# A change to a kernel

A Trainium2 kernel in raw Bass. Each change is traced through the code before it is run; then its result is given, and at the end why.

## The inputs

The reference program's inputs, by name, type and shape:

~~~text
x: float32 [128, 32, 128]
cond_2048: float32 [128, 256]
L0_cond_W_in: float32 [512, 128]
L0_cond_W_conv: float32 [256, 1, 4]
L0_cond_b_conv: float32 [256]
L0_cond_ln_g: float32 [256]
L0_cond_ln_b: float32 [256]
L0_cond_W_xproj: float32 [48, 256]
L0_cond_W_dt: float32 [16, 16]
L0_cond_b_dt: float32 [16]
L0_cond_A_log: float32 [16]
L0_cond_D: float32 [256]
L0_cond_W_out: float32 [128, 256]
L0_ffn_Wqkv: float32 [6, 128, 3072]
L0_ffn_q_scale: float32 [6, 64]
L0_ffn_k_scale: float32 [6, 64]
L0_ffn_Wo: float32 [6, 1024, 128]
L0_ffn_ln_g: float32 [6, 128]
L0_ffn_ln_b: float32 [6, 128]
L0_ffn_W1: float32 [6, 128, 682]
L0_ffn_b1: float32 [6, 682]
L0_ffn_W2: float32 [6, 341, 128]
L0_ffn_b2: float32 [6, 128]
~~~

## The kernel

This version passes the check below. Parts that the changes do not touch are left out, as marked.

~~~python
from contextlib import ExitStack
import numpy as np
import concourse.bass as bass
from concourse import mybir
F32 = mybir.dt.float32
BF16 = mybir.dt.bfloat16
F32R = mybir.dt.float32r
ALU = mybir.AluOpType
ACT = mybir.ActivationFunctionType
AX = mybir.AxisListType
P = 128
# ... lines 12 to 18 stand in the diff
HID = 341
QK_SCALE = 8.0
TOKENS = B * S
TILE_B = P // S
GT = 4
GTOK = GT * P
TILES = TOKENS // P
GROUPS = TILES // GT
NG = DEPTH * GROUPS
NT = NG * GT
HP = HEADS // 2
HBLK = [(0, 128), (128, 128), (256, HID - 256)]
LN_EPS = 1e-5
NORM_SHIFT = 20
NEG = -1e30
ROT_OPS = 6
FFN_DMAS = 10
EXP_LN = "natural_log_exp_and_others"
def wait_for(eng, sem, count):
    if isinstance(count, int) and count <= 0:
        return
    eng.wait_ge(sem, count)
def cond_block(nc, d, res):
    with ExitStack() as ctx:
        def sb(name, shape, dt=F32):
            return ctx.enter_context(nc.sbuf_tensor(name, shape, dt))
        def pb(name, shape):
            return ctx.enter_context(nc.psum_tensor(name, shape, F32))
        def sem(name):
            return ctx.enter_context(nc.semaphore(name))
        ident = sb("c_ident", [P, P])
        win = sb("c_win", [P, 4, DM])
        winT = sb("c_winT", [DM, 4, P])
        wtap = sb("c_wtap", [DM, TAPS, DI])
        wconv = sb("c_wconv", [P, DI, TAPS])
        wx = sb("c_wx", [NPROJ, DI])
        wxdt = sb("c_wxdt", [DS, DI])
        wdtT = sb("c_wdtT", [DS, DS])
        proj_w = sb("c_proj_w", [P, 2, NPROJ])
        wout = sb("c_wout", [DM, DI])
        woutT = sb("c_woutT", [P, 2, DM])
        bconv = sb("c_bconv", [P, DI])
        lng = sb("c_lng", [P, DI])
        lnb = sb("c_lnb", [P, DI])
        dskip = sb("c_dskip", [P, DI])
        bdt = sb("c_bdt", [P, DS])
        alog = sb("c_alog", [P, DS])
        neg_a = sb("c_neg_a", [P, DS])
        temb = sb("c_temb", [P, DI])
        tap_bias = sb("c_tap_bias", [P, TAPS, DI])
        tap_tmp = sb("c_tap_tmp", [P, DI])
        x_ring = sb("c_x_ring", [P, 4, DM])
        xT_ring = sb("c_xT_ring", [DM, 4, P])
        xn = sb("c_xn", [P, S, DI])
        gate = sb("c_gate", [P, S, DI])
        pre = sb("c_pre", [P, 2, DI])
# ... lines 75 to 79 left out
        u = sb("c_u", [P, 2, DS, DI])
# ... lines 81 to 83 left out
        pconv = pb("c_pconv", [P, 512])
        pgate = pb("c_pgate", [P, 512])
        ptr = pb("c_ptr", [P, 512])
# ... lines 87 to 114 left out
        with nc.Block() as block:
            @block.sync
            def _(sp):
                sp.dma_start(ident[:], d["ident"]).then_inc(w_in_loaded, 16)
                sp.dma_start(win[:], d["W_in"].rearrange("(r p) m -> p r m", p=P)).then_inc(w_in_loaded, 16)
                sp.dma_start(wx[:], d["W_xproj"]).then_inc(w_in_loaded, 16)
                sp.dma_start(wout[:], d["W_out"]).then_inc(w_in_loaded, 16)
                sp.dma_start(wxdt[:], d["W_xproj"][2 * DS:NPROJ, :]).then_inc(w_in_loaded, 16)
                sp.dma_start(wdtT[:], d["W_dt"].rearrange("d e -> e d")).then_inc(w_in_loaded, 16)
                for k in range(4):
                    sp.dma_start(x_ring[:, k, :], d["x"][:, k, :]).then_inc(x_loaded[k], 16)
                with sp.Fori(1, S // 4) as i:
                    for k in range(4):
                        sp.wait_ge(x_transposed, i * 4 + k - 3)
                        sp.dma_start(x_ring[:, k, :], d["x"][:, bass.ds(i * 4 + k, 1), :]
                                     .rearrange("b o m -> b (o m)")).then_inc(x_loaded[k], 16)
            @block.gpsimd
            def _(pool):
                pool.memset(eps_c[:], LN_EPS).then_inc(consts, 1)
                pool.memset(xT_ring[:], 0.0).then_inc(consts, 1)
                row = lambda name: d[name].rearrange("(o n) -> o n", o=1)
                pool.dma_start(wconv[:].rearrange("p c k -> p (c k)"),
                               d["W_conv"].rearrange("(o c) i k -> o (c i k)", o=1)
                               .to_broadcast([P, DI * TAPS])).then_inc(small_loaded, 16)
                for tile, name, n in ((bconv, "b_conv", DI), (lng, "ln_g", DI), (lnb, "ln_b", DI), (dskip, "D", DI),
                                      (bdt, "b_dt", DS), (alog, "A_log", DS)):
                    pool.dma_start(tile[:], row(name).to_broadcast([P, n])).then_inc(small_loaded, 16)
                pool.dma_start(temb[:], d["cond"]).then_inc(small_loaded, 16)
                with pool.Fori(0, S // NB) as b:
                    pool.wait_ge(scaled_done, b + 1)
                    x_b = xn[:, bass.ds(b * NB, NB), :]
                    pool.tensor_tensor(x_b, x_b, lnb[:].unsqueeze(1).to_broadcast([P, NB, DI]), ALU.add)\
                        .then_inc(shifted, 1)
            @block.tensor
            def _(pe):
                pe.wait_ge(w_in_loaded, 6 * 16)
                for r in range(4):
                    last = pe.transpose(ptr[:, r * P:(r + 1) * P], win[:, r, :], ident[:])
                last.then_inc(set_up, 1)
                for f in range(2):
                    pe.transpose(pconv[:, f * P:(f + 1) * P], wout[:, f * P:(f + 1) * P], ident[:])
                    last = pe.transpose(pconv[:, 256 + f * NPROJ:256 + (f + 1) * NPROJ], wx[:, f * P:(f + 1) * P],
                                        ident[0:NPROJ, 0:NPROJ])
                last.then_inc(set_up, 1)
                for f in range(2):
                    last = pe.matmul(pgate[:, f * DS:(f + 1) * DS], wxdt[:, f * P:(f + 1) * P], wdtT[:],
                                     start=True, stop=True)
                last.then_inc(set_up, 1)
                pe.wait_ge(set_up_used, 4)
                pe.wait_ge(taps_ready, TAPS)
                def transpose_x(t, k):
                    if isinstance(t, int) and t >= S:
                        return
                    pe.wait_ge(x_loaded[k], (t // 4 + 1) * 16)
                    wait_for(pe, xT_ready, t)
                    pe.transpose(ptr[:, 0:P], x_ring[:, k, :], ident[:]).then_inc(x_transposed, 1)
                def step(t, k, more):
                    pe.wait_ge(xT_ready, t + 1)
                    wait_for(pe, pre_ready, t)
                    for tap in range(TAPS):
                        one = pe.matmul(pconv[:, 0:DI], xT_ring[:, (k + 1 + tap) % 4, :], wtap[:, tap, :],
                                        start=(tap == 0), stop=(tap == TAPS - 1))
                        if tap == 0:
                            one.then_inc(oldest_read, 1)
                    one.then_inc(conv_done, 1)
                    if more:
                        transpose_x(t + 1, (k + 1) % 4)
                    wait_for(pe, gate_ready, t)
                    pe.matmul(pgate[:, 0:DI], xT_ring[:, k, :], winT[:, 2:4, :], start=True, stop=True)\
                        .then_inc(gate_done, 1)
                transpose_x(0, 0)
                for t in range(4):
                    step(t, t, True)
                with pe.Fori(1, S // 4 - 1) as i:
                    for k in range(4):
                        step(i * 4 + k, k, True)
                for t in range(S - 4, S):
                    step(t, t % 4, t + 1 < S)
            @block.scalar
            def _(act):
                act.wait_ge(set_up, 1)
                act.copy(winT[:].rearrange("m r p -> m (r p)"), ptr[:]).then_inc(set_up_used, 1)
                act.wait_ge(set_up, 2)
                act.copy(woutT[:].rearrange("p f m -> p (f m)"), pconv[:, 0:2 * P]).then_inc(set_up_used, 1)
                act.copy(proj_w[:, :, 0:2 * DS],
                         pconv[:, 256:256 + 2 * NPROJ].rearrange("p (f n) -> p f n", f=2)[:, :, 0:2 * DS])\
                    .then_inc(set_up_used, 1)
                act.wait_ge(set_up, 3)
                act.copy(proj_w[:, :, 2 * DS:NPROJ], pgate[:, 0:2 * DS].rearrange("p (f n) -> p f n", f=2))\
                    .then_inc(set_up_used, 1)
                def xT_copy(t, k):
                    act.wait_ge(x_transposed, t + 1)
                    wait_for(act, oldest_read, t)
                    if not isinstance(t, int) or t >= 4:
                        wait_for(act, gate_done, t - 3)
                    act.copy(xT_ring[:, k, :], ptr[:, 0:P]).then_inc(xT_ready, 1)
                def step(t, k, more):
# ... lines 212 to 214 left out
                    act.activation(xn[:, bass.ds(t, 1), :].rearrange("p o c -> p (o c)"), pre[:, k % 2, :], ACT.Silu)\
                        .then_inc(silu_done, 1)
                    act.wait_ge(gate_done, t + 1)
                    act.activation(gate[:, bass.ds(t, 1), :].rearrange("p o c -> p (o c)"), pgate[:, 0:DI], ACT.Silu)\
# ... lines 219 to 232 left out
                act.activation(rstd[:], ln_tmp[:], ACT.Exp, scale=-0.5).then_inc(rstd_ready, 1)
                def square(b, k):
                    act.wait_ge(shifted, b + 1)
                    wait_for(act, sums_done, b - 1)
                    act.activation(sqs[:, k, :, :], xn[:, bass.ds(b * NB, NB), :], ACT.Square).then_inc(sq_done, 1)
# ... lines 238 to 245 left out
                act.activation(nrm[:], ln_tmp[:], ACT.Exp, scale=0.5).then_inc(nrm_ready, 1)
                act.activation(neg_a[:], alog[:], ACT.Tanh).then_inc(nrm_ready, 1)
            @block.vector
            def _(dve):
                dve.wait_ge(small_loaded, 8 * 16)
                dve.wait_ge(set_up_used, 1)
                for k in range(TAPS):
                    dve.tensor_tensor(wtap[:, k, :], winT[:, 0:2, :].rearrange("m r p -> m (r p)"), wconv[:, :, k],
                                      ALU.mult).then_inc(taps_ready, 1)
                done = 0
                for t in range(TAPS):
                    dve.tensor_tensor(tap_tmp[:], temb[:], wconv[:, :, TAPS - 1 - t], ALU.mult).then_inc(chain, 1)
                    done += 1
                    dve.wait_ge(chain, done)
                    dve.tensor_tensor(tap_bias[:, t, :], tap_tmp[:], bconv[:] if t == 0 else tap_bias[:, t - 1, :],
                                      ALU.add).then_inc(chain, 1)
                    done += 1
                    dve.wait_ge(chain, done)
                def statistics(t, k):
                    dve.wait_ge(silu_done, t + 1)
                    wait_for(dve, aggr_done, t - 1)
                    dve.bn_stats(stats[:, k % 2, :], xn[:, bass.ds(t, 1), :].rearrange("p o c -> p (o c)"))\
                        .then_inc(stats_done, 1)
                    dve.wait_ge(stats_done, t + 1)
                    if not isinstance(t, int) or t:
# ... lines 271 to 276 left out
                def step(t, k):
                    dve.wait_ge(conv_done, t + 1)
                    wait_for(dve, silu_done, t - 1)
                    bias = tap_bias[:, min(t, TAPS - 1) if isinstance(t, int) else TAPS - 1, :]
                    dve.tensor_tensor(pre[:, k % 2, :], pconv[:, 0:DI], bias, ALU.add).then_inc(pre_ready, 1)
# ... lines 282 to 288 left out
                        statistics(i * 4 + k - 1, (k - 1) % 4)
                statistics(S - 1, (S - 1) % 4)
                keep(S - 1, (S - 1) % 4)
                dve.wait_ge(rstd_ready, 1)
                def scaled(b):
                    for q in range(NB):
                        t = b * NB + q
                        x_t = xn[:, bass.ds(t, 1), :].rearrange("p o c -> p (o c)")
                        dve.tensor_scalar(x_t, x_t, mv[:, bass.ds(t, 1), 0], rstd[:, bass.ds(t, 1)],
                                          ALU.subtract, ALU.mult).then_inc(centred, 1)
                    dve.wait_ge(centred, NB * b + NB)
                    x_b = xn[:, bass.ds(b * NB, NB), :]
                    dve.tensor_tensor(x_b, x_b, lng[:].unsqueeze(1).to_broadcast([P, NB, DI]), ALU.mult)\
                        .then_inc(scaled_done, 1)
                def summed(b, k):
                    dve.wait_ge(sq_done, b + 1)
                    dve.reduce_sum(nrm[:, bass.ds(b * NB, NB)], sqs[:, k, :, :], AX.X).then_inc(sums_done, 1)
                scaled(0)
                scaled(1)
                with dve.Fori(1, S // NB // 2) as i:
                    for k in range(2):
                        scaled(i * 2 + k)
                        summed(i * 2 + k - 2, k)
                for k in range(2):
                    summed(S // NB - 2 + k, k)
                dve.wait_ge(sums_done, S // NB)
                dve.tensor_scalar(nrm[:], nrm[:], 1e-19, 1.0, ALU.max, ALU.min).then_inc(norm_clamped, 1)
# ... lines 316 to 326 stand in the diff
    bd = sb("s_bd", [P, 2, DS])
    cm = sb("s_cm", [P, 2, DS])
# ... lines 329 to 348 stand in the diff
    live = lambda t: not isinstance(t, int) or 0 <= t < S
    def turns(eng, turn):
        for t in range(-2, 4):
            turn(t, t % 2)
        with eng.Fori(2, S // 2 - 1) as i:
            for k in range(2):
                turn(i * 2 + k, k)
        for t in range(S - 2, S + 2):
            turn(t, t % 2)
# ... lines 358 to 368 stand in the diff
                wait_for(pe, proj_read, 2 * t)
                wait_for(pe, dt_pre, t)
                for f in range(2):
                    last = pe.matmul(pproj[:, 0:NPROJ], xnT[:, f, :], proj_w[:, f, :], start=(f == 0), stop=(f == 1))
# ... lines 373 to 383 stand in the diff
                wait_for(pe, zT_copied, t)
                for f in range(2):
                    last = pe.transpose(pzT[:, f * P:(f + 1) * P], z[:, k, f * P:(f + 1) * P], ident[:])
                last.then_inc(zT_done, 1)
            def output(t):
                pe.wait_ge(zT_copied, t + 1)
                wait_for(pe, res_written, t)
                for f in range(2):
                    last = pe.matmul(pout[:, 0:P], woutT[:, f, :], zT[:, f, :], start=(f == 0), stop=(f == 1))
# ... lines 393 to 399 stand in the diff
                    project(t + 2)
                if live(t - 2):
                    output(t - 2)
                if live(t):
                    y_product(t, k)
            turns(pe, turn)
        @block.scalar
        def _(act):
# ... lines 408 to 423 stand in the diff
                    act.copy(zT[:].rearrange("p f b -> p (f b)"), pzT[:, 0:2 * P]).then_inc(zT_copied, 1)
# ... lines 425 to 440 stand in the diff
                    wait_for(pool, y_done, t - 1)
                    side = h[:, k, 0:PS, :]
# ... lines 443 to 506 stand in the diff
                    gated(t - 1, 1 - k)
            dve.memset(h[:, 1, :, :], 0.0).then_inc(zeroed, 1)
            dve.wait_ge(zeroed, 1)
            turns(dve, turn)
def stack(nc, d, res):
    with ExitStack() as ctx:
        def sb(name, shape, dt=F32):
            return ctx.enter_context(nc.sbuf_tensor(name, shape, dt))
        def pb(name, shape):
            return ctx.enter_context(nc.psum_tensor(name, shape, F32))
        def sem(name):
            return ctx.enter_context(nc.semaphore(name))
        ident = sb("ident_sb", [P, P])
        ident_b = sb("ident_b", [P, P], BF16)
        center = sb("center_sb", [P, P])
        mean = sb("mean_sb", [P, P])
        mask_f = sb("mask_f", [P, HEADS * S])
        mask_b = sb("mask_b", [P, HEADS * S], BF16)
        rot_const = sb("rot_const", [P, 4, DH])
        eps_c = sb("eps_c", [P, 1])
        norm_c = sb("norm_c", [P, 1])
        w_raw = sb("w_raw", [DM, 3 * INNER])
        w_hi = sb("w_hi", [DM, 3 * INNER], F32R)
        w_lo = sb("w_lo", [DM, 3 * INNER], F32R)
        wo = sb("wo", [P, HP, DM])
        w1 = sb("w1", [DM, 2 * HID])
        w2 = sb("w2", [P, 3, DM])
# ... lines 534 to 561 left out
        pa = [pb(f"pa{k}", [P, INNER]) for k in range(2)]
        px = pb("px", [P, INNER])
        ps = pb("ps", [P, HEADS * S])
        pg = pb("pg", [P, GTOK])
        names = """const_loaded mask_ready zeroed wqkv_loaded wo_loaded ffn_loaded
# ... lines 567 to 571 left out
            gate_done gate_out gelu_done a_done h_ready w2_done res_ready""".split()
# ... lines 573 to 594 left out
        class Live:
            def __init__(self, i, j):
                k = i if isinstance(i, int) else 2
                n = k * GT + j
                last = NG if isinstance(i, int) else NG + 9
                nt = last * GT
# ... lines 601 to 603 left out
                self.prev = 1 <= k <= last
                self.prev2 = 2 <= k <= last + 1
        with nc.Block() as block:
            @block.sync
            def _(sp):
                for dst, name in ((ident, "ident"), (center, "center"), (mean, "mean"), (mask_f, "mask")):
                    sp.dma_start(dst[:], d[name]).then_inc(s["const_loaded"], 16)
                sp.dma_start(rot_const[:].rearrange("p a e -> p (a e)"), d["rot"]).then_inc(s["const_loaded"], 16)
                def of(name, l):
                    ap = d[name][bass.ds(l, 1)]
                    return ap.rearrange("o a b -> (o a) b") if len(ap.shape) == 3 else ap
                def load_qkv(l):
                    sp.dma_start(w_raw[:], of("Wqkv", l)).then_inc(s["wqkv_loaded"], 16)
                def load_scales(l):
                    for c, name in enumerate(("q_scale", "k_scale")):
                        sp.dma_start(qk_scale[:, c, :], of(name, l).to_broadcast([P, DH]))\
                            .then_inc(s["qk_scale_loaded"], 16)
                def load_wo(l):
                    sp.dma_start(wo[:], of("Wo", l).rearrange("(h p) m -> p h m", p=P)).then_inc(s["wo_loaded"], 16)
                def load_ffn(l):
                    sp.dma_start(w1[:], of("W1", l)).then_inc(s["ffn_loaded"], 16)
                    w2_l, b1_l = of("W2", l), of("b1", l)
                    two = 2 * P
                    sp.dma_start(w2[:, 0:2, :], w2_l[0:two, :].rearrange("(h p) m -> p h m", p=P))\
                        .then_inc(s["ffn_loaded"], 16)
                    sp.dma_start(w2[0:HID - two, 2, :], w2_l[two:HID, :]).then_inc(s["ffn_loaded"], 16)
                    for c in range(2):
                        at = c * HID
                        sp.dma_start(b1[:, c, 0:2], b1_l[:, at:at + two].rearrange("o (h p) -> p (o h)", p=P))\
                            .then_inc(s["ffn_loaded"], 16)
                        sp.dma_start(b1[0:HID - two, c, 2:3], b1_l[:, at + two:at + HID].rearrange("o p -> p o"))\
                            .then_inc(s["ffn_loaded"], 16)
                    for c, name in enumerate(("ffn_ln_g", "ffn_ln_b", "b2")):
                        sp.dma_start(ln_par[:, c:c + 1], of(name, l).rearrange("o p -> p o"))\
                            .then_inc(s["ffn_loaded"], 16)
                load_qkv(0)
                load_scales(0)
                load_wo(0)
                load_ffn(0)
                def next_layer(l):
                    sp.wait_ge(s["wo_done"], l * GROUPS)
                    load_wo(l)
                    sp.wait_ge(s["res_ready"], l * GROUPS + GROUPS)
                    load_ffn(l)
                with sp.Fori(1, DEPTH) as l:
                    sp.wait_ge(s["w_lo_ready"], 3 * l)
                    load_qkv(l)
                    sp.wait_ge(s["rot_ready"], ROT_OPS * l)
                    load_scales(l)
                    next_layer(l)
            @block.tensor
            def _(pe):
                def qkv(i, j):
# ... lines 657 to 659 left out
                    for c, full, free in ((0, "q_full", ("norm_k", n)), (1, "k_full", ("v_out", n)),
# ... lines 661 to 664 left out
                        for half in range(2):
                            at = slice(c * INNER + half * 512, c * INNER + half * 512 + 512)
                            for k, (x, w) in enumerate(((xs_hi, w_hi), (xs_hi, w_lo), (xs_lo, w_hi))):
                                last = pe.matmul(pa[(u + c) % 2][:, half * 512:half * 512 + 512], x[:, j % 2, :],
                                                 w[:, at], start=(k == 0), stop=(k == 2))
                        last.then_inc(s[full], 1)
                        yield
                def transposes(n, c, ready, free, done):
                    pe.wait_ge(s[ready], n + 1)
                    wait_for(pe, s[free[0]], free[1])
                    for hp in range(HP):
                        last = pe.transpose(px[:, hp * P:(hp + 1) * P], qk_r[:, c, hp * P:(hp + 1) * P], ident[:])
                    last.then_inc(s[done], 1)
                def scores(n):
# ... lines 679 to 682 left out
                    for hp in range(HP):
                        for b in range(TILE_B):
                            rows = slice(b * S, (b + 1) * S)
                            last = pe.matmul(ps[rows, hp * 2 * S:(hp + 1) * 2 * S], qT[:, hp, rows],
                                             kT[:, hp, b, :, :].rearrange("p h j -> p (h j)"), start=False, stop=True,
                                             skip_group_check=True)
                    last.then_inc(s["scores_done"], 1)
                def weigh_values(n, j, scored):
# ... lines 691 to 696 left out
                    for h in range(HEADS):
                        at = (h % 2) * DH
                        last = pe.matmul(px[at:at + DH, (h // 2) * P:(h // 2 + 1) * P],
                                         v[:, (j - 2) % GT, h * DH:(h + 1) * DH], pT[:, h, :], start=True, stop=True,
                                         skip_group_check=True)
                    last.then_inc(s["pv_done"], 1)
                def project_out(g, lo, hi):
# ... lines 704 to 707 left out
                    for hp in range(lo, hi):
                        heads_out = oT[:, bass.ds(g % 2, 1), hp, :, :].rearrange("p o t n -> p (o t n)")
                        last = pe.matmul(pg[:], wo[:, hp, :], heads_out,
                                         start=(hp == 0), stop=(hp == HP - 1))
                    if hi == HP:
                        last.then_inc(s["wo_done"], 1)
# ... lines 714 to 720 left out
                def gate_block(g, k):
# ... lines 722 to 726 left out
                    at, m = HBLK[k]
                    pe.matmul(pg[0:m, :], w1[:, HID + at:HID + at + m], fn[:], start=True, stop=True)\
                        .then_inc(s["gate_done"], 1)
                def a_block(g, k):
                    if k == 0:
                        pe.wait_ge(s["gate_out"], 3 * g + 3)
                    else:
                        pe.wait_ge(s["h_ready"], 3 * g + k)
                    at, m = HBLK[k]
                    pe.matmul(pg[0:m, :], w1[:, at:at + m], fn[:], start=True, stop=True).then_inc(s["a_done"], 1)
                def down(g):
                    pe.wait_ge(s["h_ready"], 3 * g + 3)
                    for k, (at, m) in enumerate(HBLK):
                        last = pe.matmul(pg[:], w2[0:m, k, :], gt[0:m, k, :], start=(k == 0), stop=(k == 2))
                    last.then_inc(s["w2_done"], 1)
# ... lines 742 to 787 left out
                pe.wait_ge(s["zeroed"], 8)
                group_steps(pe, body, lambda l: None)
            @block.scalar
            def _(act):
# ... lines 792 to 806 left out
                def shift_hi(n, k):
                    at = bass.ds((n % TILES) * P, P)
# ... lines 809 to 811 left out
                    act.copy(xs_hi[0:64, k, :], res[0:64, at]).then_inc(s["xs_hi_ready"], 1)
                    late(act.copy, xs_hi[64:P, k, :], res[64:P, at]).then_inc(s["xs_hi_ready"], 1)
                def new_layer(l):
# ... lines 815 to 817 left out
                    for c in range(3):
                        at = slice(c * INNER, (c + 1) * INNER)
                        act.copy(w_hi[:, at], w_raw[:, at]).then_inc(s["w_hi_ready"], 1)
                def body(i):
                    for j in range(GT):
# ... lines 823 to 838 left out
                        if live.prev2 and j == 0:
# ... lines 840 to 842 left out
                            act.activation(frs[:], frs[:], ACT.Exp, scale=-0.5).then_inc(s["frs_ready"], 1)
# ... lines 844 to 866 left out
                        if live.prev and j == 3:
                            at = (i - 1) % GROUPS * GTOK
                            act.wait_ge(s["res_attn"], i)
                            act.copy(fs[0:64, :], res[0:64, bass.ds(at, GTOK)]).then_inc(s["fs_ready"], 1)
                            late(act.copy, fs[64:P, :], res[64:P, bass.ds(at, GTOK)]).then_inc(s["fs_ready"], 1)
                        if live.score:
                            act.wait_ge(s["sub_done"], n)
                            act.activation(pr[:], sm[:], ACT.Exp, scale=QK_SCALE).then_inc(s["exp_done"], 1)
# ... lines 875 to 882 left out
                act.wait_ge(s["zeroed"], 8)
# ... lines 884 to 886 left out
            def _(dve):
                def sum_squares(c, n, sq_sem, sum_sem, clamp, inv):
# ... lines 889 to 892 left out
                    dve.tensor_scalar(ss[:, c, :], ss[:, c, :], 2.0 ** NORM_SHIFT, 1e-24 * 2.0 ** NORM_SHIFT,
                                      ALU.mult, ALU.max).then_inc(s[clamp], 1)
# ... lines 895 to 905 left out
                def new_layer(l):
                    for c in range(3):
                        at = slice(c * INNER, (c + 1) * INNER)
# ... lines 909 to 917 left out
                def gated(g, k):
# ... lines 919 to 922 left out
                    dve.scalar_tensor_tensor(gt[0:m, k, :], pg[0:m, :], b1[0:m, 0, k:k + 1], gt[0:m, k, :],
                                             ALU.add, ALU.mult).then_inc(s["h_ready"], 1)
                def body(i):
                    for j in range(GT):
# ... lines 927 to 936 left out
                        if live.prev2 and j == 0:
                            dve.wait_ge(s["frs_ready"], i - 1)
                            dve.wait_ge(s["ffn_loaded"], ((i - 2) // GROUPS + 1) * FFN_DMAS * 16)
                            dve.tensor_tensor(fn[:], fc[:], frs[:], ALU.mult).then_inc(s["fn_mul"], 1)
# ... lines 941 to 953 left out
                        if live.prev and j == 3:
                            dve.wait_ge(s["wo_done"], i)
                            r = res[:, bass.ds((i - 1) % GROUPS * GTOK, GTOK)]
                            dve.tensor_tensor(r, pg[:], r, ALU.add).then_inc(s["res_attn"], 1)
# ... lines 958 to 980 left out
                dve.memset(eps_c[:], LN_EPS).then_inc(s["zeroed"], 1)
                dve.memset(norm_c[:], 0.5 * NORM_SHIFT * float(np.log(2.0))).then_inc(s["zeroed"], 1)
                dve.memset(gt[:], 0.0).then_inc(s["zeroed"], 1)
                dve.wait_ge(s["const_loaded"], 5 * 16)
                dve.tensor_copy(ident_b[:], ident[:]).then_inc(s["mask_ready"], 1)
# ... lines 986 to 989 left out
            def _(pool):
                def shift_lo(n, k):
                    at = bass.ds((n % TILES) * P, P)
                    rest = lambda dst, src: pool.tensor_tensor(dst, src, hi, ALU.subtract)
                    pool.wait_ge(s["xs_hi_ready"], 2 * n + 2)
                    hi = xs_hi[0:64, k, :].bitcast(F32)
                    rest(xs_lo[0:64, k, :], res[0:64, at]).then_inc(s["xs_ready"], 1)
                    pool.wait_ge(s["xs_ready"], 2 * n + 1)
                    hi = xs_hi[64:P, k, :].bitcast(F32).rearrange("p (b t) -> p b t", t=S)[:, :, 1:S]
                    late(rest, xs_lo[64:P, k, :], res[64:P, at]).then_inc(s["xs_ready"], 1)
# ... lines 1000 to 1009 left out
                def rotate(c, n, cos, sin, rot_done):
                    pool.wait_ge(s[sin], 2 * n + 2)
                    pool.wait_ge(s[cos], n + 1)
                    pool.tensor_tensor(qk_r[:, c, :], qk_r[:, c, :], qk_t[:, c, :], ALU.add).then_inc(s[rot_done], 1)
# ... lines 1014 to 1042 left out
                pool.memset(kT[:], 0.0).then_inc(s["zeroed"], 1)
                pool.memset(pT[:], 0.0).then_inc(s["zeroed"], 1)
                pool.memset(xs_hi[:].bitcast(F32), 0.0).then_inc(s["zeroed"], 1)
                pool.memset(xs_lo[:].bitcast(F32), 0.0).then_inc(s["zeroed"], 1)
                pool.memset(fs[:], 0.0).then_inc(s["zeroed"], 1)
                pool.wait_ge(s["zeroed"], 8)
# ... lines 1049 to 1051 left out
def add_input(nc, d, res):
    with ExitStack() as ctx:
        def sb(name, shape):
            return ctx.enter_context(nc.sbuf_tensor(name, shape, F32))
        def sem(name):
            return ctx.enter_context(nc.semaphore(name))
        ident = sb("o_ident", [P, P])
        x_in = sb("o_x", [P, GROUPS, GT, DM])
        out = sb("o_out", [P, GROUPS, GT, DM])
        pt = [ctx.enter_context(nc.psum_tensor(f"o_pt{k}", [P, GTOK], F32)) for k in range(2)]
# ... lines 1062 to 1065 left out
        with nc.Block() as block:
            @block.sync
            def _(sp):
                sp.dma_start(ident[:], d["ident"]).then_inc(ident_loaded, 16)
                for g in range(GROUPS):
                    sp.dma_start(x_in[:, g], x_v[g]).then_inc(x_loaded[g], 16)
                for g in range(GROUPS):
                    sp.wait_ge(added, g + 1)
                    sp.dma_start(out_v[g], out[:, g]).then_inc(stored, 16)
                sp.wait_ge(stored, 16 * GROUPS)
            @block.tensor
            def _(pe):
                pe.wait_ge(ident_loaded, 16)
                for g in range(GROUPS):
                    wait_for(pe, added, g - 1)
                    for c in range(GT):
                        at = g * GTOK + c * P
                        last = pe.transpose(pt[g % 2][:, c * P:(c + 1) * P], res[:, at:at + P], ident[:])
                    last.then_inc(turned, 1)
            @block.vector
            def _(dve):
                for g in range(GROUPS):
                    dve.wait_ge(turned, g + 1)
                    dve.wait_ge(x_loaded[g], 16)
                    dve.tensor_tensor(out[:, g].rearrange("p c m -> p (c m)"), pt[g % 2][:],
                                      x_in[:, g].rearrange("p c m -> p (c m)"), ALU.add).then_inc(added, 1)
def build(nc, d):
    with ExitStack() as ctx:
        ctx.enter_context(nc.allow_non_contiguous_dma(reason="small parameters laid out as columns"))
        res = ctx.enter_context(nc.sbuf_tensor("res", [DM, TOKENS], F32))
# ... lines 1096 to 1106 left out
def _shape_constants():
# ... lines 1108 to 1116 left out
    scale = ((half + f(0.4 * DH)) / f(1.4 * DH))[None, :] ** ((t - f(S // 2)) / f(S // 2))[:, None]
# ... lines 1118 to 1137 left out
~~~

## The check

Each version is built for the chip and then run in the instruction-level simulator with its race detector on. The run must end, and the outputs must be finite and agree with the reference within bounds. A version can fail by a data race, a semaphore race, a deadlock, NaN or inf, wrong values, a read of memory that it has not written, or a refusal by the build. The simulator fills memory that was never written with NaN and refuses most reads of bytes that still belong to an earlier tile.

## Change 1, to the kernel above

~~~diff
--- before.py
+++ after.py
@@ -12,7 +12,7 @@
 B, S, DM = 128, 32, 128
 DI, DS, TAPS = 256, 16, 4
 NPROJ = 3 * DS
-PS = 3
+PS = 1
 NB = 4
 DEPTH, HEADS, DH = 6, 16, 64
 INNER = HEADS * DH
@@ -316,11 +316,12 @@
                 dve.wait_ge(nrm_ready, 2)
                 dve.tensor_scalar(neg_a[:], neg_a[:], -0.01, None, ALU.mult).then_inc(chain, 1)
         scan_phase(nc, ctx, sb, sem, pb, dict(ident=ident, xn=xn, gate=gate, nrm=nrm, neg_a=neg_a, proj_w=proj_w,
-                                              woutT=woutT, bdt=bdt, dskip=dskip, ptr=ptr, pproj=pgate, res=res, u=u))
+                                              woutT=woutT, bdt=bdt, dskip=dskip, ptr=ptr, pproj=pgate, pconv=pconv, res=res))
 def scan_phase(nc, ctx, sb, sem, pb, a):
     ident, xn, gate, nrm, neg_a = a["ident"], a["xn"], a["gate"], a["nrm"], a["neg_a"]
-    proj_w, woutT, bdt, dskip, ptr, pproj, res, u = (a[k] for k in "proj_w woutT bdt dskip ptr pproj res u".split())
-    NS = DS * DI
+    proj_w, woutT, bdt, dskip, ptr, pproj, res = (a[k] for k in "proj_w woutT bdt dskip ptr pproj res".split())
+    PAIRS = [(s, min(s + 2, DS)) for s in range(PS, DS, 2)]
+    NPAIR = len(PAIRS)
     x_now = sb("s_x", [P, 2, DI])
     xnT = sb("s_xnT", [P, 2, P])
     decay = sb("s_decay", [P, 2, DS])
@@ -329,20 +330,23 @@
     dtp = sb("s_dtp", [P, DS])
     dtt = sb("s_dtt", [P, DS])
     h = sb("s_h", [P, 2, DS, DI])
+    side_u = sb("s_side_u", [P, 2, PS, DI])
     cdiag = sb("s_cdiag", [P, 2, DS, P])
     dx = sb("s_dx", [P, 2, DI])
     z = sb("s_z", [P, 2, DI])
     zT = sb("s_zT", [P, 2, P])
     py = [pb(f"s_py{k}", [P, 512]) for k in range(2)]
     pout = pb("s_pout", [P, 512])
-    pzT = pb("s_pzT", [P, 512])
+    pzT = a["pconv"]
+    pu = [pb(f"s_pu{k}", [P, 2, DI]) for k in range(2)]
     x_copied, xT_done, xT_copied = sem("s_x_copied"), sem("s_xT_done"), sem("s_xT_copied")
-    proj_done, proj_read, dt_pre, dt_tanh, decay_ready = (sem(n) for n in (
-        "s_proj_done", "s_proj_read", "s_dt_pre", "s_dt_tanh", "s_decay_ready"))
-    u_ready, h_cell, h_ready = sem("s_u_ready"), sem("s_h_cell"), sem("s_h_ready")
+    proj_done, proj_read, dt_pre, dt_tanh, decay_mul, decay_ready = (sem(n) for n in (
+        "s_proj_done", "s_proj_read", "s_dt_pre", "s_dt_tanh", "s_decay_mul", "s_decay_ready"))
+    side_u_ready, u_ready, u_read, h_ready = (sem(n) for n in (
+        "s_side_u_ready", "s_u_ready", "s_u_read", "s_h_ready"))
     side_mul, side_ready = sem("s_side_mul"), sem("s_side_ready")
-    cdiag_ready, dx_ready, y_done, z_sum, z_ready = (sem(n) for n in (
-        "s_cdiag_ready", "s_dx_ready", "s_y_done", "s_z_sum", "s_z_ready"))
+    cdiag_ready, dx_ready, y_done, z_ready = (sem(n) for n in (
+        "s_cdiag_ready", "s_dx_ready", "s_y_done", "s_z_ready"))
     zT_done, zT_copied, out_done, res_written, zeroed = (sem(n) for n in (
         "s_zT_done", "s_zT_copied", "s_out_done", "s_res_written", "s_zeroed"))
     at = lambda buf, t: buf[:, bass.ds(t, 1), :].rearrange("p o c -> p (o c)")
@@ -358,11 +362,11 @@
     with nc.Block() as block:
         @block.tensor
         def _(pe):
-            def transpose_x(t, k):
-                pe.wait_ge(x_copied, t + 1)
+            def transpose_x(t):
                 wait_for(pe, xT_copied, t)
+                x_t = at(xn, t)
                 for f in range(2):
-                    last = pe.transpose(ptr[:, f * P:(f + 1) * P], x_now[:, k, f * P:(f + 1) * P], ident[:])
+                    last = pe.transpose(ptr[:, f * P:(f + 1) * P], x_t[:, f * P:(f + 1) * P], ident[:])
                 last.then_inc(xT_done, 1)
             def project(t):
                 pe.wait_ge(xT_copied, t + 1)
@@ -373,11 +377,12 @@
                 last.then_inc(proj_done, 1)
             def y_product(t, k):
                 pe.wait_ge(cdiag_ready, t + 1)
+                pe.wait_ge(dx_ready, t + 1)
+                wait_for(pe, z_ready, t - 1)
+                pe.matmul(py[k][:, 0:DI], ident[:], dx[:, k, :], start=True, stop=False)
                 pe.wait_ge(h_ready, t + 1)
-                wait_for(pe, z_sum, t - 1)
                 for s in range(DS):
-                    last = pe.matmul(py[k][:, 0:DI], cdiag[:, k, s, :], h[:, k, s, :], start=(s == 0),
-                                     stop=(s == DS - 1))
+                    last = pe.matmul(py[k][:, 0:DI], cdiag[:, k, s, :], h[:, k, s, :], start=False, stop=(s == DS - 1))
                 last.then_inc(y_done, 1)
             def transpose_z(t, k):
                 pe.wait_ge(z_ready, t + 1)
@@ -393,7 +398,7 @@
                 last.then_inc(out_done, 1)
             def turn(t, k):
                 if live(t + 2):
-                    transpose_x(t + 2, k)
+                    transpose_x(t + 2)
                 if live(t - 2):
                     transpose_z(t - 2, k)
                 if live(t + 2):
@@ -408,16 +413,25 @@
             def outer(t, k):
                 act.wait_ge(proj_read, 2 * t + 1)
                 act.wait_ge(x_copied, t + 1)
-                wait_for(act, h_cell, (DS - PS) * (t - 1))
                 wait_for(act, side_ready, t - 1)
-                for s in range(DS):
-                    act.activation(u[:, k, s, :], x_now[:, k, :], ACT.Copy, scale=bd[:, k, s:s + 1])\
-                        .then_inc(u_ready, 1)
+                for s in range(PS):
+                    last = act.activation(side_u[:, k, s, :], x_now[:, k, :], ACT.Copy, scale=bd[:, k, s:s + 1])
+                last.then_inc(side_u_ready, 1)
+                for q, (lo, hi) in enumerate(PAIRS):
+                    wait_for(act, u_read, NPAIR * t + q - 1)
+                    for s in range(lo, hi):
+                        last = act.activation(pu[q % 2][:, s - lo, :], x_now[:, k, :], ACT.Copy, scale=bd[:, k, s:s + 1])
+                    last.then_inc(u_ready, 1)
             def turn(t, k):
                 if live(t + 1):
-                    outer(t + 1, 1 - k)
+                    act.wait_ge(dt_pre, t + 2)
+                    wait_for(act, decay_mul, t + 1)
+                    act.activation(dtt[:], dtp[:], ACT.Tanh).then_inc(dt_tanh, 1)
+                if live(t):
+                    outer(t, k)
                 if live(t + 2):
                     act.wait_ge(xT_done, t + 3)
+                    wait_for(act, proj_done, t + 2)
                     act.copy(xnT[:].rearrange("p f b -> p (f b)"), ptr[:, 0:2 * P]).then_inc(xT_copied, 1)
                 if live(t - 2):
                     act.wait_ge(zT_done, t - 1)
@@ -425,16 +439,12 @@
                     act.wait_ge(out_done, t - 1)
                     act.copy(res[:].rearrange("p (b t) -> p b t", t=S)[:, :, bass.ds(t - 2, 1)],
                              pout[:, 0:P].rearrange("p (b o) -> p b o", o=1)).then_inc(res_written, 1)
-                if live(t + 2):
-                    act.wait_ge(dt_pre, t + 3)
-                    wait_for(act, decay_ready, 2 * (t + 1) + 1)
-                    act.activation(dtt[:], dtp[:], ACT.Tanh).then_inc(dt_tanh, 1)
             turns(act, turn)
         @block.gpsimd
         def _(pool):
             def turn(t, k):
                 if live(t):
-                    pool.wait_ge(decay_ready, 2 * t + 2)
+                    pool.wait_ge(decay_ready, t + 1)
                     if isinstance(t, int) and t == 0:
                         pool.wait_ge(zeroed, 1)
                     wait_for(pool, h_ready, t)
@@ -443,64 +453,60 @@
                     pool.tensor_tensor(side, h[:, 1 - k, 0:PS, :], decay[:, k, 0:PS].unsqueeze(2)
                                        .to_broadcast([P, PS, DI]), ALU.mult).then_inc(side_mul, 1)
                     pool.wait_ge(side_mul, t + 1)
-                    pool.wait_ge(u_ready, DS * t + PS)
-                    pool.tensor_tensor(side, side, u[:, k, 0:PS, :], ALU.add).then_inc(side_ready, 1)
+                    pool.wait_ge(side_u_ready, t + 1)
+                    pool.tensor_tensor(side, side, side_u[:, k, :, :], ALU.add).then_inc(side_ready, 1)
                 if live(t):
-                    wait_for(pool, z_sum, t - 1)
-                    pool.wait_ge(x_copied, t + 1)
-                    pool.tensor_tensor(dx[:, k, :], x_now[:, k, :], dskip[:], ALU.mult).then_inc(dx_ready, 1)
-                if live(t + 2):
-                    wait_for(pool, u_ready, DS * (t + 1))
-                    wait_for(pool, xT_done, t + 1)
-                    wait_for(pool, dx_ready, t + 1)
-                    pool.tensor_copy(x_now[:, k, :], at(xn, t + 2)).then_inc(x_copied, 1)
+                    wait_for(pool, y_done, t - 1)
+                    pool.tensor_tensor(dx[:, k, :], at(xn, t), dskip[:], ALU.mult).then_inc(dx_ready, 1)
+                if live(t + 1):
+                    pool.wait_ge(dt_tanh, t + 2)
+                    wait_for(pool, h_ready, t)
+                    pool.tensor_tensor(decay[:, 1 - k, :], dtt[:], neg_a[:], ALU.mult).then_inc(decay_mul, 1)
+                    pool.wait_ge(decay_mul, t + 2)
+                    pool.tensor_scalar(decay[:, 1 - k, :], decay[:, 1 - k, :], 1.0, None, ALU.add)\
+                        .then_inc(decay_ready, 1)
                 if live(t + 1):
                     pool.wait_ge(proj_read, 2 * (t + 1) + 2)
                     wait_for(pool, y_done, t)
                     pool.tensor_tensor(cdiag[:, 1 - k, :, :], ident[:].unsqueeze(1).to_broadcast([P, DS, P]),
                                        cm[:, 1 - k, :].unsqueeze(2).to_broadcast([P, DS, P]), ALU.mult)\
                         .then_inc(cdiag_ready, 1)
+                if live(t + 2):
+                    wait_for(pool, u_ready, NPAIR * (t + 1))
+                    pool.tensor_copy(x_now[:, k, :], at(xn, t + 2)).then_inc(x_copied, 1)
             turns(pool, turn)
         @block.vector
         def _(dve):
             def project(t, k):
                 dve.wait_ge(proj_done, t + 1)
-                wait_for(dve, u_ready, DS * (t - 1))
+                wait_for(dve, u_ready, NPAIR * (t - 1))
                 dve.tensor_scalar(bd[:, k, :], pproj[:, 0:DS], nrm[:, bass.ds(t, 1)], None, ALU.mult)\
                     .then_inc(proj_read, 1)
                 wait_for(dve, cdiag_ready, t - 1)
                 dve.tensor_copy(cm[:, k, :], pproj[:, DS:2 * DS]).then_inc(proj_read, 1)
                 wait_for(dve, dt_tanh, t)
                 dve.tensor_tensor(dtp[:], pproj[:, 2 * DS:NPROJ], bdt[:], ALU.add).then_inc(dt_pre, 1)
-            def set_decay(t, k):
-                dve.wait_ge(dt_tanh, t + 1)
-                dve.tensor_tensor(decay[:, k, :], dtt[:], neg_a[:], ALU.mult).then_inc(decay_ready, 1)
-                dve.wait_ge(decay_ready, 2 * t + 1)
-                dve.tensor_scalar(decay[:, k, :], decay[:, k, :], 1.0, None, ALU.add).then_inc(decay_ready, 1)
             def scan(t, k):
-                dve.wait_ge(decay_ready, 2 * t + 2)
+                dve.wait_ge(decay_ready, t + 1)
                 wait_for(dve, h_ready, t)
                 wait_for(dve, y_done, t - 1)
-                for s in range(PS, DS):
-                    dve.wait_ge(u_ready, DS * t + s + 1)
-                    dve.scalar_tensor_tensor(h[:, k, s, :], h[:, 1 - k, s, :], decay[:, k, s:s + 1], u[:, k, s, :],
-                                             ALU.mult, ALU.add).then_inc(h_cell, 1)
-                dve.wait_ge(h_cell, (DS - PS) * (t + 1))
+                for q, (lo, hi) in enumerate(PAIRS):
+                    dve.wait_ge(u_ready, NPAIR * t + q + 1)
+                    for s in range(lo, hi):
+                        last = dve.scalar_tensor_tensor(h[:, k, s, :], h[:, 1 - k, s, :], decay[:, k, s:s + 1],
+                                                        pu[q % 2][:, s - lo, :], ALU.mult, ALU.add)
+                    last.then_inc(u_read, 1)
+                dve.wait_ge(u_read, NPAIR * (t + 1))
                 dve.wait_ge(side_ready, t + 1)
                 flat = h[:, k, :, :].rearrange("p s c -> p (s c)")
                 dve.tensor_scalar(flat, flat, 10.0, -10.0, ALU.min, ALU.max).then_inc(h_ready, 1)
             def gated(t, k):
                 dve.wait_ge(y_done, t + 1)
-                dve.wait_ge(dx_ready, t + 1)
                 wait_for(dve, zT_done, t - 1)
-                dve.tensor_tensor(z[:, k, :], py[k][:, 0:DI], dx[:, k, :], ALU.add).then_inc(z_sum, 1)
-                dve.wait_ge(z_sum, t + 1)
-                dve.tensor_tensor(z[:, k, :], z[:, k, :], at(gate, t), ALU.mult).then_inc(z_ready, 1)
+                dve.tensor_tensor(z[:, k, :], py[k][:, 0:DI], at(gate, t), ALU.mult).then_inc(z_ready, 1)
             def turn(t, k):
                 if live(t):
                     scan(t, k)
-                if live(t + 1):
-                    set_decay(t + 1, 1 - k)
                 if live(t + 2):
                     project(t + 2, k)
                 if live(t - 1):
~~~

### Trace

1. Hunks in order.
 - `PS` goes 3 to 1.
 - `u` leaves the argument dict and `pconv` enters it; `NS` goes, `PAIRS` and `NPAIR` arrive.
 - `side_u` (SBUF) and `pu` (two PSUM tensors) are new; `pzT` becomes `pconv`. Semaphores `h_cell` and `z_sum` go; `decay_mul`, `side_u_ready` and `u_read` come.
 - PE: `transpose_x` reads `xn` directly; `y_product` starts with an identity matmul of `dx`.
 - ACT: `outer(t)` moves to turn t and writes `side_u` and `pu`; the tanh moves first; the `xnT` copy gains a `proj_done` wait.
 - Pool: takes over `decay`; `dx` reads `xn`; the `x_now` copy moves last.
 - DVE: `set_decay` goes, `scan` reads `pu`, `gated` is one multiply.

2. PSUM space. `pu` is 2 x 256 x 4 = 2048 bytes, one bank each. The printed tensors are `pconv`, `pgate`, `ptr`, two `py`, `pout`, two `pu`: eight banks, exactly the eight the Trainium skill's PSUM page gives. A further PSUM tensor in lines 87 to 114 would break this, but none is printed.

3. SBUF space. Printed `cond_block` tensors sum to 132224 bytes per partition, `u` (32768) included. `res` adds 16384, giving 148608. The scan tensors before the change are 2048+1024+3x128+2x64+32768+16384+2048+2048+1024 = 57856, giving 206464. A separate `sqs` of 8192 would already have overrun about 208 KiB, so in the passing code it must share storage such as `u`. The other unseen names (`stats`, `mv`, `rstd`, `ln_tmp`, `nrm`, `eps_c` among them) come to about 700 bytes. With `side_u` at 2 x 1 x 256 x 4 = 2048, the total is about 209200 against roughly 208 KiB = 212992. It fits by about 3.7 KB.

4. Pairs. `range(1, 16, 2)` gives (1,3), (3,5), ..., (15,16): `NPAIR` is 8, the last pair holding one state. Does an odd pair count upset the `q % 2` banks between tokens? Eight is even, so pair number 8t+q uses bank q%2 throughout. ACT waits `u_read >= 8t+q-1`, meaning pair 8t+q-2, the previous user of that bank, has been read. At t=0, q=0 and 1 pass free and q=2 needs 1; at t=1, q=0 needs 7. ACT and DVE are therefore never in one `pu` bank together.

5. Increments only on the last operation of a pair. Does `u_ready` or `u_read` cover the first state? ACT and DVE are strict FIFO by the Trainium skill's TensorE page, and the last operation has the same shape as the first, so its completion stands behind the first one's. The clip then waits `u_read >= 8(t+1)` explicitly before reading `h`. Covered.

6. Operands. ACT writes fp32 to PSUM with a per-partition scale, legal. `scalar_tensor_tensor` has `h` in SBUF and one PSUM tensor, within the one-PSUM-input rule. `gated` reads `py` in PSUM and `gate` in SBUF. Pool touches only `dtt`, `neg_a`, `decay`, `dx`, `xn`, `cdiag`, `x_now`: all SBUF.

7. `y_product`. The identity matmul has `start=True` and clears the bank's bits; the sixteen that follow use `start=False` and accumulate dx + y, the old sum. Can it overwrite `py[k]` before t-2 is read? `z_ready >= t-1` is incremented by the multiply that reads `py`, so token t-2 is finished. `dx_ready >= t+1` covers the new operand, and Pool rewrites `dx[k]` only after `y_done >= t-1`, which covers its new PE reader.

8. Moved reads of `x_now`. PE and `dx` now read `xn`, finished in the earlier block and not written here. `x_now` is left with ACT alone; Pool's copy for t+2 waits `u_ready >= 8(t+1)`, all of `outer(t)`, with the `side_u` reads ahead of it on ACT. `bd[k]` is rewritten in `project(t+2)` after the same count. `side_u[k]` is rewritten after `side_ready >= t-1`, which is token t-2 consumed.

9. `decay`. Pool writes token t+1 into `decay[1-k]`, last read at t-1. `h_ready >= t` says that scan ended, and that clip had waited for Pool's own side of t-1. Turn -1 gives `decay_ready` 1, which `scan(0)` and the side product wait for; each token adds one. `dtt` is overwritten by the tanh of t+1 only after `decay_mul >= t+1`, when the multiply of t has read it. `dtp` still waits `dt_tanh >= t`. The add after `decay_mul >= t+2` is ordered on Pool as well.

10. `xnT`, `ptr`, `pconv`. With the tanh moved ahead, does the `xnT` copy of t+2 still follow the projection of t+1? `wait_for(act, proj_done, t + 2)` closes it. `ptr` is protected by `xT_copied`. `pconv` as `pzT` has no other user in this block; `zT_done` and `zT_copied` alternate PE and ACT on it.

11. `h`. Pool and DVE write `h[k]` after `h_ready >= t` and `y_done >= t-1`: t-1's read of it as source and PE's read at t-2 are both over. The clip waits `side_ready >= t+1`. `z[k]` waits `zT_done` for its former token. Token 0 reads `h[1]`, memset under `zeroed`.

12. Deadlock, first trips. Turn -2: PE transposes 0, ACT copies, PE projects, DVE gives `proj_read` 2 and `dt_pre` 1, Pool gives `x_copied` 1. Turn -1: tanh of 0, `decay` 0, `cdiag` 0, projection 1 with `dt_pre` 2. Turn 0: ACT's tanh of 1 needs `dt_pre` 2 and `decay_mul` 1, both there; `outer(0)` signals `side_u`, then alternates pairs with `scan(0)`. Only the clip needs Pool's side, whose needs are already met. ACT then copies `xnT` 2, PE projects 2, and DVE's `project(2)` needs `cdiag_ready` 1 and `dt_tanh` 2, both there. Pool's `x_now` copy waits `u_ready` 8, reached in that turn.

13. Deadlock, middle and end. In turn t, ACT's tanh needs DVE's `project(t+1)` and Pool's `decay` t, both of turn t-1. PE's projection needs the `xnT` copy, which follows `outer(t)`, which of turn t's work needs only `scan(t)`; that scan needs `decay` of turn t-1. ACT's `out_done` wait follows its `zT` copy, which PE's `output` needs. At t=31 the tanh and `decay` of 32 are skipped together by `live`; turns 32 and 33 carry only `gated`, the z transposes and output. No cycle appears.

14. Weighing. No fault is established. The riskiest new access is ACT's write of a `pu` bank that DVE reads, closed by `wait_for(act, u_read, NPAIR * t + q - 1)` together with the even pair count. What remains is the full use of PSUM, the narrow SBUF margin and last-only increments. The forecast is a pass.

Verdict before the run: it passes the check (chance of passing: 86 in 100).

### Result

The version was refused by the build.

~~~text
AssertionError: a register-held lhsT / LDWEIGHTS address is not supported with float32 operands
  line 410, in _: turns(pe, turn)
  line 359, in turns: turn(i * 2 + k, k)
  line 401, in turn: transpose_x(t + 2)
  line 369, in transpose_x: last = pe.transpose(ptr[:, f * P:(f + 1) * P], x_t[:, f * P:(f + 1) * P], ident[:])
~~~

## Trying a fix

The build refuses a float32 stationary operand whose address is held in a register. In `transpose_x` the change sets `x_t = at(xn, t)`, and `at` slices with `bass.ds(t, 1)`. The call at line 401 is reached from `turn(i * 2 + k, k)` at line 359, inside `Fori(2, S // 2 - 1)`, so `t + 2` is a register value and `pe.transpose` at line 369 takes `x_t` as the loaded operand. The unrolled turns before it have integer `t` and build. Step 8 accepted this read as finished data and step 6 did not check addresses on PE. A repair must give PE a tile at a fixed address: `x_now[:, k, :]`, which Pool already fills, since `k` is a Python integer. PE must then wait `x_copied >= t + 1`, and Pool must wait `xT_done >= t + 1` before refilling a slot. The other printed scan-block operands on PE (`cdiag`, `h`, `dx`, `z`, `zT`, `xnT` and the rest) use fixed addresses; Pool's `at(xn, t)` is no PE operand.

~~~diff
--- before.py
+++ after.py
@@ -363,9 +363,9 @@
         @block.tensor
         def _(pe):
-            def transpose_x(t):
+            def transpose_x(t, k):
+                pe.wait_ge(x_copied, t + 1)
                 wait_for(pe, xT_copied, t)
-                x_t = at(xn, t)
                 for f in range(2):
-                    last = pe.transpose(ptr[:, f * P:(f + 1) * P], x_t[:, f * P:(f + 1) * P], ident[:])
+                    last = pe.transpose(ptr[:, f * P:(f + 1) * P], x_now[:, k, f * P:(f + 1) * P], ident[:])
                 last.then_inc(xT_done, 1)
             def project(t):
@@ -399,5 +399,5 @@
             def turn(t, k):
                 if live(t + 2):
-                    transpose_x(t + 2)
+                    transpose_x(t + 2, k)
                 if live(t - 2):
                     transpose_z(t - 2, k)
@@ -474,4 +474,5 @@
                 if live(t + 2):
                     wait_for(pool, u_ready, NPAIR * (t + 1))
+                    wait_for(pool, xT_done, t + 1)
                     pool.tensor_copy(x_now[:, k, :], at(xn, t + 2)).then_inc(x_copied, 1)
             turns(pool, turn)
~~~

PE's transposes now read `x_now` at a fixed address, and both directions of its reuse are guarded. The new risk is a deadlock: PE waits for Pool's last operation of turn t, which waits for `outer(t)`. That needs `scan(t)` and `y_done >= t - 1`, from earlier PE turns, and `outer(t)` stands before the `xnT` copy on ACT, so no cycle closes. No space is added. A hidden fault in the last-only increments remains possible; a pass is likely. Chance of passing: 86 in 100.

The patched version passed the check.

The pass confirms that `x_now[:, k, :]` removes the refusal and that the new order holds; it was not run on a chip. It cures the fault for the check, giving up the direct `xn` read and an overlap: PE's transposes of t + 2 now follow `outer(t)`. "Pool must wait" is false: `u_ready` already implies `xT_done >= t + 1`, through `proj_read` in `outer(t)`. No run tested that added wait alone.

## Why change 1 failed

The rule is that a float32 operand which TensorE loads as weights needs an address fixed at build time; in a transpose that is the data, the argument after the output. It comes from the build's message. Before the change Pool's `tensor_copy` did the dynamic read of `xn`, and PE transposed a slot of `x_now` chosen by a Python int.

On a chip. The build refuses this version, so no program exists and nothing reaches a chip.

The trace in hindsight. Step 8 went wrong. It says "PE and `dx` now read `xn`, finished in the earlier block" and checks only who wrote the bytes. Step 6 tests operands for ACT, DVE and Pool but leaves out the PE transpose. Its list of what Pool touches also omits `h`, `side_u`, `dskip`, `ident` and `cm`; all are SBUF, so that conclusion stands. Step 14 then forecast a pass and named ACT's `pu` write as the riskiest new access, when the new PE read of `xn` was the one refused.

The printed code held a warning: `x_now[:, k, ...]`, `x_ring[:, k, :]` and `z[:, k, ...]` are all indexed by a Python int when transposed. Where a loop value does index a PE operand, in `oT[:, bass.ds(g % 2, 1), ...]`, it is the moving operand of `pe.matmul(pg[:], wo[:, hp, :], heads_out, ...)`. The exact rule is only in the message.

Step 2's "exactly the eight" counts only printed tensors. The patched version keeps the same eight; its pass shows that they fit. The pass also bears out the waits of steps 4, 5 and 9, which the patch left alone. The trace named no second fault, and none showed.

To carry over. When a change points the data of a float32 transpose, or the stationary operand of a float32 matmul, at another buffer, check whether its slice is indexed by a Python int or by a `Fori` value; in this build the register-held address was refused for that operand.
